# A change to a kernel

A Trainium2 kernel in raw Bass. Each change is traced through the code before it is run; then its result is given, and at the end why.

## The kernel

This version passes the check below. Parts that the changes do not touch are left out, as marked.

~~~python
from contextlib import ExitStack
import numpy as np
import concourse.bass as bass
from concourse import mybir
ds = bass.ds
F32 = mybir.dt.float32
F32R = mybir.dt.float32r
F16 = mybir.dt.float16
U8, I32, U32 = mybir.dt.uint8, mybir.dt.int32, mybir.dt.uint32
ALU = mybir.AluOpType
ACT = mybir.ActivationFunctionType
AX = mybir.AxisListType.X
P = 128
NB, L, D = 4, 512, 512
DC = 256
KC = D // P
LT = L // P
NT = NB * LT
# ... lines 19 to 21 left out
NE, M, TOPK = 32, 192, 8
EPS = 1e-5
# ... lines 24 to 31 left out
UNROLL = 8
HALF = UNROLL // 2
AHEAD = UNROLL - 2
NTILE = -(-(NB * L * TOPK // P + NE - 1) // UNROLL) * UNROLL
NMETA = NTILE + UNROLL
NSTEP = NMETA + 2
PADS = 4
NSLOT, NRAW = 4, 2
SPLIT_AHEAD, LOAD_AHEAD = 2, 3
LOADED = 4 * 16
NKEPT = 3 * LT
FIELDS = 8
CODE, EXPERT, SLOT, DRAIN, LOADS, SPLITS, GO, RLOADS = range(FIELDS)
CODE_BITS = 5
# ... lines 46 to 51 stand in the diff
    n = INTER * D
    t = np.linspace(0.0, NCTRL - 1.0, n, dtype=np.float64)
    i = np.clip(np.floor(t).astype(np.int64), 0, NCTRL - 2)
    t0, ia = t[::P], i[::P]
    ib = np.minimum(ia + 1, NCTRL - 2)
    r = (NCTRL - 1.0) / (n - 1)
    cubic = 0.5 * np.array([[0, -1, 2, -1], [2, 0, -5, 3], [0, 1, 4, -3], [0, 0, -1, 1]], np.float64)
    table = np.zeros((KC, 2, 4, 4, INTER))
    taps = np.zeros((KC, 2, 4, INTER), np.int64)
# ... lines 61 to 86 left out
def build(nc, a):
# ... lines 88 to 94 left out
    with ctx:
        X = ctx.enter_context(nc.sbuf_tensor("X", [P, NT, D], F32))
        ident = ctx.enter_context(nc.sbuf_tensor("ident", [P, P], F32))
        negA = ctx.enter_context(nc.sbuf_tensor("negA", [P, KC, NS], F32))
        kept = ctx.enter_context(nc.sbuf_tensor("kept", [P, 2, NKEPT], F32))
        bank = [ctx.enter_context(nc.psum_tensor(f"bank{i}", [P, 512], F32)) for i in range(8)]
# ... lines 101 to 109 left out
        meta = ctx.enter_context(nc.sbuf_tensor("meta", [1, FIELDS, NMETA], I32))
        idx_all = ctx.enter_context(nc.sbuf_tensor("idx_all", [P, NMETA], I32))
        W = Weights(nc, ctx, a)
        block_c(nc, a, X, ident, kept, bank, meta, idx_all, W, y0_d, y1_d, rows_d, joined)
        block_d(nc, a, X, ident, bank, meta, idx_all, W, rows_d, passed)
def mem(nc, s, block_name):
    def sb(name, shape, dt=F32):
        return s.enter_context(nc.sbuf_tensor(f"{block_name}_{name}", shape, dt))
    def sem(name):
        return s.enter_context(nc.semaphore(f"{block_name}_{name}"))
    return sb, sem
def block_a(nc, a, X, ident, negA, kept, bank, powers, first_coef, words, coef_d, dt_d, dtu_d, y0_d, bc_d, passed):
    with ExitStack() as s:
        sb, sem = mem(nc, s, "A")
# ... lines 124 to 139 left out
        pos, ex, one, ln = (sb(n, [P, KC, L]) for n in ("pos", "ex", "one", "ln"))
# ... lines 141 to 145 left out
        ld_r, r_done, c_ps, c_hi, c_lo, coef_out = (sem(n) for n in ("ld_r", "r_done", "c_ps", "c_hi", "c_lo", "coef_out"))
        ld_in, ld_first, ld_x, ld_qk, ld_w, ld_ctx = (sem(n) for n in ("ld_in", "ld_first", "ld_x", "ld_qk", "ld_w", "ld_ctx"))
        qk_ps, qk_sb = sem("qk_ps"), sem("qk_sb")
        in_ps, conv_seed, conv_step, conv_done, u_done = (sem(n) for n in ("in_ps", "conv_seed", "conv_step", "conv_done", "u_done"))
        ln_step, ln_root, xn_done, xT_ps, xT_sb = (sem(n) for n in ("ln_step", "ln_root", "xn_done", "xT_ps", "xT_sb"))
        e_ps, row_max, att_exp, att_inv, att_done = (sem(n) for n in ("e_ps", "row_max", "att_exp", "att_inv", "att_done"))
        aT_ps, aT_act, aT_dve, o_ps, x1_done = (sem(n) for n in ("aT_ps", "aT_act", "aT_dve", "o_ps", "x1_done"))
        xd_ps, xd_hi, xd_lo, xd_sb, dt_ps, dt_abs, dt_pos = (sem(n) for n in ("xd_ps", "xd_hi", "xd_lo", "xd_sb", "dt_ps", "dt_abs", "dt_pos"))
# ... lines 154 to 499 left out
def ln_tile(v, X, t, mv, rstd, out):
    mean, scale = (c.rearrange("p o -> p o") for c in (mv[:, ds(t, 1), 0], rstd[:, ds(t, 1)]))
    return v.tensor_scalar(out, X[:, ds(t, 1), :].rearrange("p o n -> p (o n)"), mean, scale, ALU.subtract, ALU.mult)
def block_b(nc, a, X, ident, negA, kept, bank, hT_hi, hT_lo, coef, words, powers, coef_d, dt_d, dtu_d, bc_d, y0_d, y1_d, passed, joined):
    with ExitStack() as s:
        sb, sem = mem(nc, s, "B")
# ... lines 506 to 510 left out
        NI, NBC, NR, NDU = 3, 3, 4, KC + 1
# ... lines 512 to 515 left out
        spare = dtu[:, NDU - 1, :]
# ... lines 517 to 529 left out
        stats, root, xn_done, tr, hT_first, hT_done = (sem(n) for n in ("stats", "root", "xn_done", "tr", "hT_first", "hT_done"))
# ... lines 531 to 534 left out
        STEPS = NB * NS
# ... lines 536 to 582 left out
        def _(sp):
# ... lines 584 to 605 left out
            steps = {drive_op(s): (s, True) for s in range(STEPS)}
# ... lines 607 to 828 left out
        def _(v):
# ... lines 830 to 961 left out
            late_sums(EARLY[2 * LT:]).then_inc(stats, 1)
            v.wait_ge(stats, 6)
            for t in EARLY:
                i = v.bn_aggr(late_mv[:, t, :], late_st[:, t, :])
            i.then_inc(stats, 1)
            v.wait_ge(stats, 7)
            v.tensor_scalar(kept[:, 0, :], late_mv[:, :, 1], EPS, None, ALU.add).then_inc(stats, 1)
# ... lines 969 to 972 left out
            v.reciprocal(kept[:, 0, :], kept[:, 0, :]).then_inc(stats, 1)
            v.wait_ge(stats, 9)
            v.scalar_tensor_tensor(out=kept[:, 1, :], in0=late_mv[:, :, 0], scalar=-1.0, in1=kept[:, 0, :], op0=ALU.mult, op1=ALU.mult).then_inc(stats, 1)
# ... lines 976 to 1020 left out
def block_c(nc, a, X, ident, kept, bank, meta, idx_all, W, y0_d, y1_d, rows_d, joined):
    with ExitStack() as s:
        sb, sem = mem(nc, s, "C")
        st, mv, rstd, shift = sb("st", [P, LT, 6]), sb("mv", [P, LT, 2]), sb("rstd", [P, LT]), sb("shift", [P, LT])
        st2, mv2, rstd2, shift2 = sb("st2", [P, NT, 6]), sb("mv2", [P, NT, 2]), sb("rstd2", [P, NT]), sb("shift2", [P, NT])
        spare = [t[:, 2:4, :].rearrange("p s n -> p (s n)").bitcast(F32) for t in (W.gu_hi, W.gu_lo)]
        small = [t[:, 2:4, :].rearrange("p s n -> p (s n)").bitcast(F32) for t in (W.d_hi, W.d_lo)]
# ... lines 1028 to 1065 stand in the diff
        ends_done, endsT_ps, past_done, meta_ps, meta_sb, m_step, hot_done, hot_used, stored = (
            sem(n) for n in ("ends_done", "endsT_ps", "past_done", "meta_ps", "meta_sb", "m_step", "hot_done", "hot_used", "stored"))
# ... lines 1068 to 1074 stand in the diff
            def load_y(b):
                sp.dma_start(y[b % 2], y0_d[b]).then_inc(ld_y[b % 2], 16)
            def store_rows(b):
                sp.wait_ge(row_done, 4 * b + 4)
                sp.dma_start(rows_d[b * L:(b + 1) * L, 0:D].rearrange("(t p) n -> p t n", p=P), row[b % 2][:, :, :]).then_inc(row_out[b % 2], 16)
            def store_share(b):
                sp.wait_ge(share_done, b + 1)
                sp.wait_ge(ids_done, 1)
                sp.dma_start(rows_d[b * L:(b + 1) * L, D:ROW].rearrange("(t p) n -> p t n", p=P), share[:, LT * b:LT * b + LT, :]).then_inc(stored, 16)
            def store_x(b):
# ... lines 1085 to 1097 stand in the diff
            store_x(1)
            store_rows(0)
            sp.wait_ge(W.ld, LOADED)
            W.load(sp, 1, 1)
            sp.wait_ge(ld_c, 16 * len(consts))
# ... lines 1103 to 1110 stand in the diff
            sp.dma_start(rows_d[NB * L:NB * L + PADS * P, D:ROW].rearrange("(t p) n -> p t n", p=P), share[:, NT:NT + PADS, :]).then_inc(stored, 16)
            for b in range(NB):
                store_share(b)
            sp.wait_ge(stored, 16 * (3 + 2 * NB))
            for i in range(2):
                sp.wait_ge(row_out[i], 16 * (NB // 2))
            for e in range(SPLIT_AHEAD, LOAD_AHEAD):
                sp.wait_ge(W.gu_split, e - NRAW + 1)
                sp.wait_ge(W.d_split, e - NRAW + 1)
                W.load(sp, e, e % NRAW)
            sp.wait_ge(W.ld, LOADED * LOAD_AHEAD)
# ... lines 1122 to 1172 stand in the diff
            for t in range(LT):
                i = v.bn_stats(st[:, t, :], X[:, NT - LT + t, :])
            i.then_inc(stats, 1)
            v.wait_ge(stats, 1)
            for t in range(LT):
                i = v.bn_aggr(mv[:, t, :], st[:, t, :])
            i.then_inc(stats, 1)
            v.wait_ge(stats, 2)
            v.tensor_scalar(rstd[:, :], mv[:, :, 1], EPS, None, ALU.add).then_inc(stats, 1)
            v.wait_ge(stats, 3)
            nr, nl = [0], [0]
            def ln_next(i):
                nl[0] += 1
                i.then_inc(ln_step, 1)
                v.wait_ge(ln_step, nl[0])
            def step(i):
                nr[0] += 1
                i.then_inc(r_step, 1)
                v.wait_ge(r_step, nr[0])
# ... lines 1192 to 1195 left out
            def one(t):
                return t[:, :].rearrange("p (t o) -> p t o", o=1).broadcast_to([P, LT, NE])
            def add(b):
                for t in range(LT):
                    v.wait_ge(yT_ps, 4 * b + t + 1)
                    v.tensor_tensor(X[:, LT * b + t, :], bank[t][:, :], X[:, LT * b + t, :], ALU.add).then_inc(x2_done, 1)
            def variance(b):
                for t in range(LT):
                    v.wait_ge(x2_done, 4 * b + t + 1)
                    i = v.bn_stats(st2[:, LT * b + t, :], X[:, LT * b + t, :])
# ... lines 1206 to 1251 stand in the diff
            gate(1)
            add(0)
            variance(0)
            add(1)
            gate(2)
            normal(0)
            variance(1)
            add(2)
            gate(3)
            normal(1)
            variance(2)
# ... lines 1263 to 1274 stand in the diff
            ranked = bank[7][:, :].rearrange("p (t e) -> p t e", t=NT)
            step(v.tensor_scalar(need_i[:, :], total, P - 1.0, None, ALU.add))
            step(v.tensor_scalar(need_s[:, :], need_i[:, :], 7, None, ALU.logical_shift_right))
            step(v.tensor_scalar(need[:, :], need_s[:, :], 1.0, None, ALU.max))
            v.tensor_tensor_scan(ends[:, :], ones_f[:, :], need[:, :], 0.0, ALU.mult, ALU.add).then_inc(ends_done, 1)
            v.wait_ge(ends_done, 1)
# ... lines 1281 to 1309 stand in the diff
            ln_next(v.tensor_scalar(i0, sc, UNROLL - 1.0, None, ALU.add))
            ln_next(v.tensor_scalar(i1, i0, 3, 4, ALU.logical_shift_right, ALU.logical_shift_left))
            ln_next(v.tensor_scalar(meta[:, RLOADS, 1:NMETA], i1[:, 1:NMETA], 16.0, None, ALU.add))
# ... lines 1313 to 1328 stand in the diff
                    q = LT * b + t
                    at, by = (kept[:, 1, q:q + 1], kept[:, 0, q:q + 1]) if b < NB - 1 else (shift[:, t:t + 1], guess[:, t:t + 1])
                    act.activation(z[b][:, t, :], X[:, q, :], ACT.Silu, bias=at, scale=by).then_inc(z_done, 1)
# ... lines 1332 to 1387 stand in the diff
            act.wait_ge(slots_done, 1)
            for t in range(NT):
                if t >= 2:
# ... lines 1391 to 1435 stand in the diff
                    pe.matmul(bank[7][:, t * NE:(t + 1) * NE], before[:, :], chosen[:, t, :], start=t == 0, stop=t == NT - 1)
                    if t < NT - 1:
                        later = chosen[:, t:t + 1, :].broadcast_to([P, NT - 1 - t, NE])
                        pe.matmul(bank[7][:, (t + 1) * NE:NT * NE], ones[:, :], later, start=False, stop=False)
                    mm = pe.matmul(bank[3][:, 0:NE], ones[:, :], chosen[:, t, :], start=t == 0, stop=t == NT - 1)
                mm.then_inc(rank_ps, 1)
# ... lines 1442 to 1473 stand in the diff
            for t in range(NT):
# ... lines 1475 to 1482 stand in the diff
        sb, sem = mem(nc, ctx, "W")
        self.a = a
        self.raw_gu, self.raw_d = sb("raw_gu", [P, NRAW, KC * GUW]), sb("raw_d", [P, NRAW, 2 * D])
        self.gu_hi, self.gu_lo = (sb(f"gu_{h}", [P, NSLOT, KC * GUW], F32R) for h in ("hi", "lo"))
        self.d_hi, self.d_lo = (sb(f"d_{h}", [P, NSLOT, 2 * D], F32R) for h in ("hi", "lo"))
        self.ld, self.gu_hi_done, self.d_hi_done, self.gu_split, self.d_split, self.cleared = (sem(n) for n in ("ld", "gu_hi_done", "d_hi_done", "gu_split", "d_split", "cleared"))
    def clear(self, v, first):
        return v.memset(self.d_hi[0:P - MR, first:first + 2, D:2 * D].bitcast(F32), 0.0)
# ... lines 1491 to 1495 left out
    def slot(t, i):
        return t[:, ds(i, 1), :].rearrange("p o n -> p (o n)")
    def piece(self, sp, e, i, n):
        raw, name, half = (self.raw_gu, "wgu", KC * GUW // 2) if n < 2 else (self.raw_d, "wd", D)
        cols = slice(n % 2 * half, n % 2 * half + half)
        sp.dma_start(self.slot(raw, i)[:, cols], self.a[name][ds(e, 1), :, cols].rearrange("o p n -> p (o n)")).then_inc(self.ld, 16)
# ... lines 1502 to 1504 left out
def block_d(nc, a, X, ident, bank, meta, idx_all, W, rows_d, passed):
    with ExitStack() as s:
        sb, sem = mem(nc, s, "D")
# ... lines 1508 to 1516 left out
        tokens_done, spans_ps, d_step, drains_done = (sem(n) for n in ("tokens_done", "spans_ps", "d_step", "drains_done"))
        pT, piT, pgu, py = bank[0], [bank[1], bank[7]], [bank[2], bank[3]], [bank[4], bank[5]]
        ld_rows = [sem(f"ld_rows{i}") for i in range(UNROLL)]
        added = [sem(f"added{i}") for i in range(4)]
        indexed = sem("indexed")
        xT_ps, xT_first, xT_sb, gu_ps, sil_done, inner_done, iT_ps, iT_first, iT_sb, y_ps, y_sb = (
            sem(n) for n in ("xT_ps", "xT_first", "xT_sb", "gu_ps", "sil_done", "inner_done", "iT_ps", "iT_first", "iT_sb", "y_ps", "y_sb"))
        block = s.enter_context(nc.Block())
        slot = W.slot
# ... lines 1526 to 1536 left out
        def _(sp):
# ... lines 1538 to 1540 left out
            with sp.Fori(0, NTILE // UNROLL) as q:
                with sp.If(field(sp, GO, q * UNROLL, 1) > 0):
                    fetch(sp, loads, LOADS, q * UNROLL)
                    to_load = [held(sp, r, 1) for r in loads]
                    for i in range(UNROLL):
                        t = q * UNROLL + i
                        with sp.If(to_load[i] > 0):
                            e = field(sp, EXPERT, t, NE - 1 - LOAD_AHEAD)
                            sp.wait_ge(W.gu_split, e + (LOAD_AHEAD - NRAW + 1))
                            sp.sem_inc(passed)
                            sp.wait_ge(W.d_split, e + (LOAD_AHEAD - NRAW + 1))
                            sp.sem_inc(passed)
                            raw = ring(sp, e, LOAD_AHEAD, NRAW)
                            for n in range(4):
                                sp.wait_ge(W.ld, (e + LOAD_AHEAD) * LOADED + 16 * n)
# ... lines 1556 to 1563 left out
        def _(pe):
            def turn_rows(i):
                for k in range(KC):
                    mm = pe.transpose(pT[:, k * P:(k + 1) * P], rows[i][:, k * P:(k + 1) * P], ident[:, :])
                mm.then_inc(xT_ps, 1)
# ... lines 1569 to 1610 left out
            with pe.Fori(0, NTILE // UNROLL) as q:
                with pe.If(held(pe, go, 1) > 0):
# ... lines 1613 to 1617 left out
                    for i in range(UNROLL):
# ... lines 1619 to 1630 left out
                        first, last = slice(0, P), slice(P, 2 * P)
# ... lines 1632 to 1640 left out
        def _(act):
# ... lines 1642 to 1647 left out
            def split_gate_up(e1):
                act.wait_ge(W.ld, (e1 + SPLIT_AHEAD) * LOADED)
                act.sem_inc(passed)
                raw, buf = ring(act, e1, SPLIT_AHEAD - 1, NRAW), ring(act, e1, SPLIT_AHEAD - 1, NSLOT)
                act.activation(slot(W.gu_hi, buf), slot(W.raw_gu, raw), ACT.Copy).then_inc(W.gu_hi_done, 1)
            def split_down(e1):
                raw, buf = ring(act, e1, SPLIT_AHEAD - 1, NRAW), ring(act, e1, SPLIT_AHEAD - 1, NSLOT)
                W.split_down_hi(act, raw, buf).then_inc(W.d_hi_done, 1)
# ... lines 1656 to 1683 left out
        def _(v):
            def weigh(tile, i, row, col):
# ... lines 1686 to 1688 left out
                def twice(t):
# ... lines 1690 to 1709 left out
            def step(i):
                nd[0] += 1
                i.then_inc(d_step, 1)
                v.wait_ge(d_step, nd[0])
# ... lines 1714 to 1734 left out
            with v.Fori(0, NTILE // HALF) as q:
                with v.If((held(v, codes[0], CODE_GU * SECOND * SECOND - 1) & CODE_GO) > 0):
                    code = [held(v, r, CODE_GU * SECOND * SECOND - 1) for r in codes]
                    for i in range(HALF):
                        t = q * HALF + i
                        with v.If(code[i] > CODE_GU * SECOND - 1):
                            e1 = v.snap((code[i] >> (GU_BITS + SECOND_BITS)) & (SECOND - 1), min_val=1, max_val=NE - SPLIT_AHEAD)
                            raw, buf = ring(v, e1, SPLIT_AHEAD - 1, NRAW), ring(v, e1, SPLIT_AHEAD - 1, NSLOT)
                            v.wait_ge(W.d_hi_done, e1 + SPLIT_AHEAD)
                            v.sem_inc(passed)
                            v.tensor_tensor(slot(W.d_lo, buf), slot(W.raw_d, raw), slot(W.d_hi, buf), ALU.subtract).then_inc(W.d_split, 1)
                        with v.If((code[i] & (CODE_GU * (SECOND - 1))) > 0):
                            e1 = v.snap((code[i] >> GU_BITS) & (SECOND - 1), min_val=1, max_val=NE - SPLIT_AHEAD)
                            raw, buf = ring(v, e1, SPLIT_AHEAD - 1, NRAW), ring(v, e1, SPLIT_AHEAD - 1, NSLOT)
                            v.wait_ge(W.gu_hi_done, e1 + SPLIT_AHEAD)
                            v.sem_inc(passed)
                            v.tensor_tensor(slot(W.gu_lo, buf), slot(W.raw_gu, raw), slot(W.gu_hi, buf), ALU.subtract).then_inc(W.gu_split, 1)
# ... lines 1752 to 1757 left out
        def _(g):
# ... lines 1759 to 1774 left out
            fetch(g, drains, DRAIN, 0)
            with g.Fori(0, NTILE // UNROLL) as q:
                with g.If(held(g, go, 1) > 0):
                    to_drain = [held(g, r, 1) for r in drains]
                    for i in range(UNROLL):
# ... lines 1780 to 1782 left out
                        if i == HALF:
                            fetch(g, drains, DRAIN, q * UNROLL + UNROLL)
# ... lines 1785 to 1799 left out
def kernel(**inputs):
# ... lines 1801 to 1817 left out
    tiles = np.arange(NMETA, dtype=np.float32)
    arrays = {
# ... lines 1820 to 1830 left out
        "taps_gate": windows(x["L0_ffn_gate_cp"]), "taps_up": windows(x["L0_ffn_up_cp"]),
        "taps_down": windows(x["L0_ffn_down_cp"]).reshape(-1, D, 4).transpose(0, 2, 1).reshape(-1, INTER),
        "gk": chunked(x["L1_ffn_gate_kernel"]),
        "wgu": gu, "wd": down,
        "tok": np.arange(1, NB * L + 1, dtype=np.float32).reshape(NT, P).T[:, None, :] * np.array([1, 2], np.float32)[:, None],
# ... lines 1836 to 1842 stand in the diff
    }
    nc = bacc.Bacc("TRN2", target_bir_lowering=False, num_devices=1)
    a, sent = {}, {}
    for name, v in arrays.items():
        sent[f"in_{name}"] = np.ascontiguousarray(v)
        a[name] = nc.dram_tensor(f"in_{name}", v.shape, mybir.dt.from_np(v.dtype), kind="ExternalInput").ap()
    a["out"] = nc.dram_tensor("out_x", (NB * L + PADS * P, D), F32, kind="ExternalOutput").ap()
    build(nc, a)
    return run(nc, [sent], core_ids=[0]).results[0]["out_x"][:NB * L].reshape(NB, L, D)
~~~

## The check

Each version is built for the chip and then run in the instruction-level simulator with its race detector on. The run must end, and the outputs must be finite and agree with the reference within bounds. A version can fail by a data race, a semaphore race, a deadlock, NaN or inf, wrong values, a read of memory that it has not written, or a refusal by the build. The simulator fills memory that was never written with NaN and refuses most reads of bytes that still belong to an earlier tile.

## Change 1, to the kernel above

~~~diff
--- before.py
+++ after.py
@@ -46,6 +46,7 @@
 CODE_SHARE = 1 << CODE_BITS
 SECOND_BITS = CODE_BITS + 1
 SECOND = 1 << SECOND_BITS
+TAKEN = 1 << 15
 RSQRT_SEED = float(0x5F3759DF)
 CODE_GO, CODE_GU, GU_BITS = CODE_SHARE, 2 * CODE_SHARE, CODE_BITS + 1
 def spline_constants():
@@ -1028,38 +1029,46 @@
         z = [sb(f"z{i}", [P, LT, L])[:, :, :] for i in range(2)] + [small[n].rearrange("p (t l) -> p t l", t=LT) for n in (1, 0)]
         y = [t[:, 0:LT * L].rearrange("p (t l) -> p t l", t=LT) for t in spare]
         HOT_END = LT * L + TOPK * NSTEP // 2
-        hot_t = [t[:, LT * L:HOT_END].bitcast(F16).rearrange("p (k n) -> p k n", k=TOPK) for t in spare]
+        HOT_V = TOPK // 2
+        hot_t = [t[:, LT * L:HOT_END].bitcast(F16) for t in spare]
+        hot_tv = [t[:, 0:HOT_V * NSTEP].rearrange("p (n k) -> p n k", k=HOT_V) for t in hot_t]
+        hot_ta = [t[:, HOT_V * NSTEP:TOPK * NSTEP].rearrange("p (k n) -> p k n", n=NSTEP) for t in hot_t]
         tau, past = (spare[0][0:NE, HOT_END + n * NMETA:HOT_END + (n + 1) * NMETA] for n in range(2))
         tau0 = spare[1][0:1, HOT_END:HOT_END + NMETA]
-        ev, sc, dd, f0, f1, i0, i1 = (small[0][0:1, n * NMETA:(n + 1) * NMETA] for n in range(7))
-        i0, i1 = i0.bitcast(I32), i1.bitcast(I32)
+        ev, sc, dd, n0, n1, i0, i1 = (small[0][0:1, n * NMETA:(n + 1) * NMETA] for n in range(7))
+        n0, n1, i0, i1 = (t.bitcast(I32) for t in (n0, n1, i0, i1))
         row = [sb(f"row{i}", [P, LT, D]) for i in range(2)]
         share = sb("share", [P, NT + PADS, NE + 1])
         gk, hT = sb("gk", [P, KC, NE]), sb("hT", [P, LT, D])
+        per_row, eps = sb("per_row", [P, P]), sb("eps", [P, 1])
         before, ones, ones_f = sb("before", [P, P], F16), sb("ones", [P, P], F16), sb("ones_f", [P, NE])
         pad, tok, padm, tok_id = sb("pad", [P, D]), sb("tok", [P, 2, NT]), sb("padm", [P, NMETA]), sb("tok_id", [P, NT + PADS], I32)
         neg_tf, twice = sb("neg_tf", [P, NT * TOPK]), sb("twice", [P, NMETA])
         guess, part = sb("guess", [P, LT]), sb("part", [P, LT])
         iota_s, iota_t = sb("iota_s", [P, P], F16), sb("iota_t", [P, NSTEP], F16)
-        lg, ex, pr, rest = (sb(n, [P, LT, NE]) for n in ("logit", "expo", "prob", "rest"))
-        mx, sm, inv, tsum, tinv = (sb(n, [P, LT]) for n in ("mx", "sm", "inv", "tsum", "tinv"))
+        lg, ex = ([sb(f"{n}{b}", [P, LT, NE]) for b in range(NB)] for n in ("logit", "expo"))
+        rest = sb("rest", [P, LT, NE])
+        mx, tsum, tinv = (sb(n, [P, LT]) for n in ("mx", "tsum", "tinv"))
         top, top_place = sb("top", [P, LT, TOPK]), sb("top_place", [P, NT, TOPK])
         chosen, place = sb("chosen", [P, NT, NE], F16), sb("place", [P, NT, NE])
         need_i, need_s = sb("need_i", [P, NE], I32), sb("need_s", [P, NE], I32)
         need, ends, base = sb("need", [P, NE]), sb("ends", [P, NE]), sb("base", [P, NE])
         slot_i, slot_s, slot_t = (sb(n, [P, NT * TOPK], I32) for n in ("slot_i", "slot_s", "slot_t"))
-        sf, tf = sb("sf", [P, NT * TOPK]), sb("tf", [P, NT * TOPK])
-        hot_s = [sb(f"hot_s{i}", [P, TOPK, P], F16) for i in range(2)]
-        HOT_V = 2
+        sf, tf = (sb(n, [P, NT, TOPK], F16) for n in ("sf", "tf"))
+        hot_s = [sb(f"hot_s{i}", [P, P, TOPK], F16) for i in range(2)]
+        free = [z[i].rearrange("p t l -> p (t l)").bitcast(F16) for i in range(2)]
+        wide_s = free[0][:, 0:P * TOPK].rearrange("p (n k) -> p n k", k=TOPK)
+        wide_t = free[0][:, P * TOPK:P * TOPK + NSTEP * HOT_V].rearrange("p (n k) -> p n k", k=HOT_V)
+        same = [free[1][:, i * P * TOPK:(i + 1) * P * TOPK].rearrange("p (n k) -> p n k", k=TOPK) for i in range(2)]
         padded = sb("padded", [P, NMETA])
+        steps = sb("steps", [P, NMETA + 1])
         ends_c, need_c = sb("ends_c", [NE, 1]), sb("need_c", [NE, 1])
-        lgT = sb("lgT", [NE, L])
-        ids_done, lgT_done = sem("ids_done"), sem("lgT_done")
+        ids_done, ld_gk, mean_ps, gk_done = (sem(n) for n in ("ids_done", "ld_gk", "mean_ps", "gk_done"))
         slots_done, hot_a_done = sem("slots_done"), sem("hot_a_done")
         ld_y, ld_c = [sem(f"ld_y{i}") for i in range(2)], sem("ld_c")
-        stats, z_done, g0_done, g_done, yT_ps, x2_done = (sem(n) for n in ("stats", "z_done", "g0_done", "g_done", "yT_ps", "x2_done"))
-        ln_step, ln_var, ln_rooted, ln_done, row_done, h_ps, h_sb, lgT_ps, lg_ps = (
-            sem(n) for n in ("ln_step", "ln_var", "ln_rooted", "ln_done", "row_done", "h_ps", "h_sb", "lgT_ps", "lg_ps"))
+        stats, z_done, g_done, yT_ps, x2_done = (sem(n) for n in ("stats", "z_done", "g_done", "yT_ps", "x2_done"))
+        ln_step, ln_var, ln_rooted, ln_done, row_done, h_ps, h_sb, lg_ps = (
+            sem(n) for n in ("ln_step", "ln_var", "ln_rooted", "ln_done", "row_done", "h_ps", "h_sb", "lg_ps"))
         r_step, r_in, r_exp, chosen_done, share_done, rank_ps = (
             sem(n) for n in ("r_step", "r_in", "r_exp", "chosen_done", "share_done", "rank_ps"))
         row_out = [sem(f"row_out{i}") for i in range(2)]
@@ -1068,7 +1077,7 @@
         block = s.enter_context(nc.Block())
         out = a["out"]
         blank = pad[:, :].rearrange("p (o n) -> p o n", o=1).broadcast_to([P, PADS, D])
-        consts = ((gk[:, :, :], "gk"), (before[:, :], "before"), (ones[:, :], "ones"), (ones_f[:, :], "ones_f"), (pad[:, :], "pad"), (tok[:, :, :], "tok"),
+        consts = ((before[:, :], "before"), (ones[:, :], "ones"), (ones_f[:, :], "ones_f"), (pad[:, :], "pad"), (tok[:, :, :], "tok"),
                   (padm[:, :], "padm"), (tok_id[:, :], "tok_id"), (iota_s[:, :], "iota_s"), (iota_t[:, :], "iota_t"), (tau, "tau"), (tau0, "tau0"))
         @block.sync
         def _(sp):
@@ -1085,13 +1094,14 @@
                 sp.wait_ge(x2_done, 4 * b + 4)
                 sp.dma_start(out[b * L:(b + 1) * L, :].rearrange("(t p) n -> p t n", p=P), X[:, b * LT:(b + 1) * LT, :]).then_inc(stored, 16)
             load_y(0)
+            sp.dma_start(gk[:, :, :], a["gk"]).then_inc(ld_gk, 16)
             load_y(1)
             W.load(sp, 0, 0)
             for dst, name in consts:
                 sp.dma_start(dst, a[name]).then_inc(ld_c, 16)
-            sp.wait_ge(g0_done, 1)
+            sp.wait_ge(g_done, 1)
             load_y(2)
-            sp.wait_ge(g_done, 1)
+            sp.wait_ge(g_done, 2)
             sp.wait_ge(joined, 16 * NB)
             load_y(3)
             store_x(0)
@@ -1103,8 +1113,8 @@
             sp.dma_start(out[NB * L:NB * L + PADS * P, :].rearrange("(t p) n -> p t n", p=P), blank).then_inc(stored, 16)
             store_rows(1)
             store_x(2)
+            store_x(3)
             store_rows(2)
-            store_x(3)
             store_rows(3)
             sp.dma_start(rows_d[NB * L:NB * L + PADS * P, 0:D].rearrange("(t p) n -> p t n", p=P), blank).then_inc(stored, 16)
             sp.wait_ge(ids_done, 1)
@@ -1122,51 +1132,56 @@
         @block.gpsimd
         def _(g):
             W.clear(g, 0).then_inc(W.cleared, 1)
+            g.memset(per_row[:, :], 1.0 / D)
+            g.memset(eps[:, :], EPS)
+            g.memset(meta[:, DRAIN, :], 0)
+            g.memset(meta[:, SPLITS, NMETA - 1:NMETA], 0)
             g.memset(share[:, NT:NT + PADS, :], 0.0).then_inc(m_step, 1)
             g.wait_ge(m_step, 1)
             g.wait_ge(ld_y[0], 16)
             g.dma_start(y0_d[NB - 1], y1_d[NB - 1], accum_op=ALU.add, max_dma_last_dim=4 * KC * L).then_inc(joined, 16)
+            def each(t, n, k):
+                return t.rearrange("p (n o) -> p n o", o=1).broadcast_to([P, n, k])
+            g.wait_ge(W.gu_hi_done, 1)
+            g.tensor_tensor(W.slot(W.gu_lo, 0), W.slot(W.raw_gu, 0), W.slot(W.gu_hi, 0), ALU.subtract).then_inc(W.gu_split, 1)
             g.wait_ge(ld_c, 16 * len(consts))
             g.tensor_copy(share[:, :, NE:NE + 1].bitcast(I32), tok_id[:, :].rearrange("p (t o) -> p t o", o=1)).then_inc(ids_done, 1)
-            g.wait_ge(W.gu_hi_done, 1)
-            g.wait_ge(x2_done, LT + 1)
-            g.tensor_tensor(W.slot(W.gu_lo, 0), W.slot(W.raw_gu, 0), W.slot(W.gu_hi, 0), ALU.subtract).then_inc(W.gu_split, 1)
             g.wait_ge(W.d_hi_done, 1)
-            g.wait_ge(x2_done, 2 * LT + 1)
+            g.wait_ge(g_done, 3)
             g.tensor_tensor(W.slot(W.d_lo, 0), W.slot(W.raw_d, 0), W.slot(W.d_hi, 0), ALU.subtract).then_inc(W.d_split, 1)
+            g.wait_ge(yT_ps, 2 * LT)
+            g.tensor_copy(wide_s[:, :, :], each(iota_s[:, :], P, TOPK))
+            g.tensor_copy(wide_t[:, :, :], each(iota_t[:, :], NSTEP, HOT_V)).then_inc(ids_done, 1)
             n = [1]
             def step(i):
                 n[0] += 1
                 i.then_inc(m_step, 1)
                 g.wait_ge(m_step, n[0])
+            g.wait_ge(past_done, 1)
+            g.tensor_scalar(past, tau, ends_c[:, 0:1], None, ALU.is_ge).then_inc(past_done, 1)
             g.wait_ge(meta_sb, 2)
             step(g.tensor_tensor(dd, tau0, sc, ALU.subtract))
             step(g.tensor_scalar(meta[:, EXPERT, :], ev, float(NE - 1), None, ALU.min))
             step(g.tensor_scalar(meta[:, GO, :], ev, float(NE), None, ALU.is_lt))
-            step(g.tensor_scalar(f0, dd, 0.0, None, ALU.is_equal))
-            step(g.tensor_scalar(meta[:, DRAIN, :], ev, 0.0, None, ALU.mult))
-            step(g.tensor_scalar(f1, ev, float(NE - 1 - LOAD_AHEAD), None, ALU.is_le))
-            step(g.tensor_tensor(f1, f1, f0, ALU.mult))
-            step(g.tensor_scalar(meta[:, LOADS, :], f1, 0.0, None, ALU.add))
-            step(g.tensor_scalar(f1, ev, float(NE - 1 - SPLIT_AHEAD), None, ALU.is_le))
-            step(g.tensor_tensor(f1, f1, f0, ALU.mult))
-            step(g.tensor_scalar(dd, ev, 1.0, None, ALU.add))
-            step(g.tensor_tensor(dd, dd, f1, ALU.mult))
-            step(g.tensor_scalar(f1, dd, float(SECOND), None, ALU.mult))
-            step(g.tensor_scalar(f0, dd, 1.0, None, ALU.mult))
-            step(g.tensor_tensor(f0[:, 1:NMETA], f1[:, 0:NMETA - 1], f0[:, 1:NMETA], ALU.add))
-            step(g.tensor_scalar(meta[:, SPLITS, 0:NMETA - 1], f0[:, 1:NMETA], 0.0, None, ALU.add))
-            step(g.tensor_scalar(meta[:, SPLITS, NMETA - 1:NMETA], f0[:, NMETA - 1:NMETA], 0.0, None, ALU.add))
-            step(g.tensor_scalar(f0, ev, float(NE - 1), None, ALU.min))
-            step(g.tensor_scalar(f1, dd, float(CODE_GU), None, ALU.mult))
-            step(g.tensor_tensor(f0[:, 1:NMETA], f1[:, 0:NMETA - 1], f0[:, 1:NMETA], ALU.add))
-            step(g.tensor_scalar(f1, f1, float(SECOND), None, ALU.mult))
-            step(g.tensor_tensor(f0[:, 3:NMETA], f1[:, 0:NMETA - 3], f0[:, 3:NMETA], ALU.add))
-            rounds = f0[:, 1:NTILE + 1].rearrange("p (r t) -> p r t", t=UNROLL)
-            step(g.tensor_scalar(f1, ev, float(NE), float(CODE_GO), ALU.is_lt, ALU.mult))
-            first = f1[:, 0:NTILE].rearrange("p (r t) -> p r t", t=UNROLL)[:, :, 0:1]
+            step(g.tensor_scalar(n0, dd, 0.0, None, ALU.is_equal))
+            step(g.tensor_scalar(n1, ev, float(NE - 1 - LOAD_AHEAD), None, ALU.is_le))
+            step(g.tensor_tensor(meta[:, LOADS, :], n1, n0, ALU.mult))
+            step(g.tensor_scalar(n1, ev, float(NE - 1 - SPLIT_AHEAD), None, ALU.is_le))
+            step(g.tensor_tensor(n1, n1, n0, ALU.mult))
+            step(g.tensor_scalar(n0, ev, 1.0, None, ALU.add))
+            step(g.tensor_tensor(n0, n0, n1, ALU.mult))
+            step(g.tensor_scalar(n1, n0, SECOND, None, ALU.mult))
+            step(g.tensor_tensor(meta[:, SPLITS, 0:NMETA - 1], n1[:, 0:NMETA - 1], n0[:, 1:NMETA], ALU.add))
+            code = meta[:, CODE, :]
+            step(g.tensor_scalar(code, ev, float(NE - 1), None, ALU.min))
+            step(g.tensor_scalar(n1, n0, CODE_GU, None, ALU.mult))
+            step(g.tensor_tensor(code[:, 1:NMETA], n1[:, 0:NMETA - 1], code[:, 1:NMETA], ALU.add))
+            step(g.tensor_scalar(n1, n1, SECOND, None, ALU.mult))
+            step(g.tensor_tensor(code[:, 3:NMETA], n1[:, 0:NMETA - 3], code[:, 3:NMETA], ALU.add))
+            rounds = code[:, 1:NTILE + 1].rearrange("p (r t) -> p r t", t=UNROLL)
+            step(g.tensor_scalar(n1, ev, float(NE), float(CODE_GO), ALU.is_lt, ALU.mult))
+            first = n1[:, 0:NTILE].rearrange("p (r t) -> p r t", t=UNROLL)[:, :, 0:1]
             step(g.tensor_tensor(rounds, rounds, first.broadcast_to([1, NTILE // UNROLL, UNROLL]), ALU.add))
-            step(g.tensor_scalar(meta[:, CODE, :], f0, 0.0, None, ALU.add))
             g.wait_ge(joined, 16 * NB)
         @block.vector
         def _(v):
@@ -1206,46 +1221,45 @@
                 ln_next(i)
                 for t in range(LT):
                     i = v.bn_aggr(mv2[:, LT * b + t, :], st2[:, LT * b + t, :])
-                ln_next(i)
-                q = slice(LT * b, LT * b + LT)
-                v.tensor_scalar(rstd2[:, q], mv2[:, q, 1], EPS, None, ALU.add).then_inc(ln_var, 1)
+                i.then_inc(ln_var, 1)
             def normal(b):
                 q = slice(LT * b, LT * b + LT)
                 v.wait_ge(ln_rooted, b + 1)
                 ln_next(v.reciprocal(rstd2[:, q], rstd2[:, q]))
                 v.scalar_tensor_tensor(out=shift2[:, q], in0=mv2[:, q, 0], scalar=-1.0, in1=rstd2[:, q], op0=ALU.mult, op1=ALU.mult).then_inc(ln_done, 1)
             def route(b):
-                v.wait_ge(lg_ps, b + 1)
-                logits = bank[6][:, b % 2 * P:b % 2 * P + P].rearrange("p (t e) -> p t e", t=LT)
+                v.wait_ge(lg_ps, LT * b + LT)
+                logits = bank[6][:, b * P:b * P + P].rearrange("p (t e) -> p t e", t=LT)
                 step(v.tensor_reduce(mx[:, :], logits, AX, ALU.max))
-                v.tensor_tensor(lg[:, :, :], logits, one(mx), ALU.subtract).then_inc(r_in, 1)
+                v.tensor_tensor(lg[b][:, :, :], logits, one(mx), ALU.subtract).then_inc(r_in, 1)
             def choose(b):
                 q = slice(LT * b, LT * b + LT)
                 v.wait_ge(r_exp, b + 1)
-                step(v.tensor_reduce(sm[:, :], ex[:, :, :], AX, ALU.add))
-                step(v.reciprocal(inv[:, :], sm[:, :]))
-                step(v.tensor_tensor(pr[:, :, :], ex[:, :, :], one(inv), ALU.mult))
                 for t in range(LT):
-                    i = v.max(top[:, t, :], pr[:, t, :])
+                    i = v.max(top[:, t, :], ex[b][:, t, :])
                 step(i)
                 for t in range(LT):
-                    i = v.match_replace(rest[:, t, :], top[:, t, :], pr[:, t, :], -1.0)
+                    i = v.match_replace(rest[:, t, :], top[:, t, :], ex[b][:, t, :], -1.0)
                 step(i)
                 v.tensor_scalar(chosen[:, q, :], rest[:, :, :], 0.0, None, ALU.is_lt).then_inc(chosen_done, 1)
+                step(v.tensor_reduce(tsum[:, :], top[:, :, :], AX, ALU.add))
+                step(v.reciprocal(tinv[:, :], tsum[:, :]))
                 v.wait_ge(chosen_done, b + 1)
-                step(v.tensor_tensor(rest[:, :, :], chosen[:, q, :], pr[:, :, :], ALU.mult))
-                step(v.tensor_reduce(tsum[:, :], rest[:, :, :], AX, ALU.add))
-                step(v.reciprocal(tinv[:, :], tsum[:, :]))
+                step(v.tensor_tensor(rest[:, :, :], chosen[:, q, :], ex[b][:, :, :], ALU.mult))
                 v.tensor_tensor(share[:, q, 0:NE], rest[:, :, :], one(tinv), ALU.mult).then_inc(share_done, 1)
             def gate(b):
                 v.wait_ge(z_done, 4 * b + 4)
                 v.wait_ge(ld_y[b % 2], 16 * (b // 2) + 16)
-                v.tensor_tensor(z[b], y[b % 2], z[b], ALU.mult).then_inc(g_done if b else g0_done, 1)
+                v.tensor_tensor(z[b], y[b % 2], z[b], ALU.mult).then_inc(g_done, 1)
             seed = guess[:, :].bitcast(I32)
             step(v.tensor_scalar(seed, rstd[:, :].bitcast(I32), 1, None, ALU.logical_shift_right))
             step(v.tensor_scalar(seed, seed, -1.0, RSQRT_SEED, ALU.mult, ALU.add))
             closer()
             closer()
+            v.wait_ge(ld_gk, 16)
+            v.wait_ge(mean_ps, 1)
+            v.scalar_tensor_tensor(out=gk[:, :, :], in0=bank[7][:, 0:NE].rearrange("p (o e) -> p o e", o=1).broadcast_to([P, KC, NE]), scalar=-1.0,
+                                   in1=gk[:, :, :], op0=ALU.mult, op1=ALU.add).then_inc(gk_done, 1)
             gate(0)
             closer()
             v.scalar_tensor_tensor(out=shift[:, :], in0=mv[:, :, 0], scalar=-1.0, in1=guess[:, :], op0=ALU.mult, op1=ALU.mult).then_inc(stats, 1)
@@ -1263,12 +1277,14 @@
             add(3)
             normal(2)
             variance(3)
-            route(0)
+            for b in range(NB - 1):
+                route(b)
             normal(3)
             choose(0)
-            for b in range(1, NB):
-                route(b)
-                choose(b)
+            choose(1)
+            route(3)
+            choose(2)
+            choose(3)
             v.wait_ge(ld_c, 16 * len(consts))
             v.wait_ge(rank_ps, NB)
             total = bank[3][:, 0:NE]
@@ -1281,29 +1297,26 @@
             step(v.tensor_tensor(base[:, :], ends[:, :], need[:, :], ALU.subtract))
             step(v.tensor_scalar(base[:, :], base[:, :], float(P), 1.0, ALU.mult, ALU.add))
             step(v.tensor_tensor(place[:, :, :], ranked, base[:, :].rearrange("p (o e) -> p o e", o=1).broadcast_to([P, NT, NE]), ALU.add))
-            v.wait_ge(endsT_ps, 1)
-            v.tensor_copy(need_c[:, :], bank[1][0:NE, 0:1])
-            step(v.tensor_copy(ends_c[:, :], bank[0][0:NE, 0:1]))
-            v.tensor_scalar(past, tau, ends_c[:, 0:1], None, ALU.is_ge).then_inc(past_done, 1)
-            step(v.tensor_tensor(place[:, :, :], place[:, :, :], chosen[:, :, :], ALU.mult))
             for t in range(NT):
                 i = v.max(top_place[:, t, :], place[:, t, :])
             step(i)
-            step(v.tensor_scalar(slot_i[:, :], top_place[:, :, :].rearrange("p t k -> p (t k)"), -1.0, None, ALU.add))
+            step(v.tensor_scalar(slot_i[:, :], top_place[:, :, :].rearrange("p t k -> p (t k)"), -1.0 - TAKEN, None, ALU.add))
             v.tensor_scalar(slot_s[:, :], slot_i[:, :], P - 1, None, ALU.bitwise_and)
             step(v.tensor_scalar(slot_t[:, :], slot_i[:, :], 7, None, ALU.logical_shift_right))
-            v.tensor_copy(sf[:, :], slot_s[:, :])
-            step(v.tensor_copy(tf[:, :], slot_t[:, :]))
+            v.tensor_copy(sf[:, :, :].rearrange("p t k -> p (t k)"), slot_s[:, :])
             v.tensor_scalar(neg_tf[:, :], slot_t[:, :], -1.0, 0.5, ALU.mult, ALU.add).then_inc(slots_done, 1)
+            step(v.tensor_copy(tf[:, :, :].rearrange("p t k -> p (t k)"), slot_t[:, :]))
+            v.wait_ge(ids_done, 2)
+            def over(t, n):
+                return t.rearrange("p (o k) -> p o k", o=1).broadcast_to([P, n, t.shape[-1]])
             for t in range(NT):
+                nr[0] += 1
+                v.tensor_tensor(same[t % 2][:, :, :], wide_s[:, :, :], over(sf[:, t, :], P), ALU.is_equal).then_inc(r_step, 1)
                 if t >= 2:
                     v.wait_ge(hot_used, t - 1)
-                for k in range(TOPK):
-                    j = t * TOPK + k
-                    i = v.tensor_scalar(hot_s[t % 2][:, k, :], iota_s[:, :], sf[:, j:j + 1], tok[:, int(k < HOT_V), t:t + 1], ALU.is_equal, ALU.mult)
-                    if k < HOT_V:
-                        v.tensor_scalar(hot_t[t % 2][:, k, :], iota_t[:, :], tf[:, j:j + 1], None, ALU.is_ge)
-                i.then_inc(hot_done, 1)
+                v.tensor_tensor(hot_tv[t % 2], wide_t[:, :, :], over(tf[:, t, 0:HOT_V], NSTEP), ALU.is_ge)
+                v.wait_ge(r_step, nr[0])
+                v.tensor_scalar(hot_s[t % 2][:, :, :], same[t % 2][:, :, :], tok[:, 0, t:t + 1], None, ALU.mult).then_inc(hot_done, 1)
             v.wait_ge(meta_sb, 2)
             ln_next(v.tensor_copy(i0, ev))
             ln_next(v.tensor_scalar(meta[:, SLOT, :], i0, NSLOT - 1, None, ALU.bitwise_and))
@@ -1313,16 +1326,18 @@
             ln_next(v.tensor_copy(meta[:, RLOADS, 0:1], i1[:, NMETA - 1:NMETA]))
             v.wait_ge(hot_used, NT)
             halves = place[:, 0:NMETA // NE + 1, :].rearrange("p t e -> p (t e)")[:, 0:NMETA]
-            step(v.tensor_copy(padded[:, :], bank[4][:, 0:NMETA]))
-            step(v.tensor_tensor(twice[:, :], bank[4][:, 1:NMETA + 1], padded[:, :], ALU.subtract))
+            step(v.tensor_copy(steps[:, :], bank[4][:, 0:NMETA + 1]))
+            step(v.scalar_tensor_tensor(out=steps[:, :], in0=bank[5][:, 0:NMETA + 1], scalar=2.0, in1=steps[:, :], op0=ALU.mult, op1=ALU.add))
+            step(v.tensor_tensor(twice[:, :], steps[:, 1:NMETA + 1], steps[:, 0:NMETA], ALU.subtract))
             v.tensor_scalar(halves, twice[:, :], 0.5, -1.0, ALU.mult, ALU.add)
             step(v.scalar_tensor_tensor(out=padded[:, :], in0=twice[:, :], scalar=0.0, in1=padm[:, :], op0=ALU.is_equal, op1=ALU.mult))
             v.tensor_tensor(idx_all[:, :], halves, padded[:, :], ALU.add)
         @block.scalar
         def _(act):
-            def split(e):
+            def split_gate_up(e):
                 act.wait_ge(W.ld, LOADED * (e + 1))
                 act.activation(W.slot(W.gu_hi, e), W.slot(W.raw_gu, e), ACT.Copy).then_inc(W.gu_hi_done, 1)
+            def split_down(e):
                 W.split_down_hi(act, e, e).then_inc(W.d_hi_done, 1)
             def silu(b):
                 for t in range(LT):
@@ -1332,56 +1347,53 @@
             def sqrt(b):
                 act.wait_ge(ln_var, b + 1)
                 q = slice(LT * b, LT * b + LT)
-                act.activation(rstd2[:, q], rstd2[:, q], ACT.Sqrt).then_inc(ln_rooted, 1)
+                act.activation(rstd2[:, q], mv2[:, q, 1], ACT.Sqrt, bias=eps[:, 0:1]).then_inc(ln_rooted, 1)
             def rows(b):
                 act.wait_ge(ln_done, b + 1)
                 if b >= 2:
                     act.wait_ge(row_out[b % 2], 16 * (b // 2))
-                    act.wait_ge(h_ps, LT * (b - 1))
                 for t in range(LT):
                     q = LT * b + t
                     act.activation(row[b % 2][:, t, :], X[:, q, :], ACT.Identity, bias=shift2[:, q:q + 1], scale=rstd2[:, q:q + 1]).then_inc(row_done, 1)
             def hidden(b):
-                if b:
-                    act.wait_ge(lgT_ps, b)
                 for t in range(LT):
+                    if b:
+                        act.wait_ge(lg_ps, LT * (b - 1) + t + 1)
                     act.wait_ge(h_ps, LT * b + t + 1)
                     act.activation(hT[:, t, :], bank[4 + t % 2][:, :], ACT.Copy).then_inc(h_sb, 1)
-            def logits(b):
-                act.wait_ge(lgT_ps, b + 1)
-                if b:
-                    act.wait_ge(lg_ps, b)
-                act.activation(lgT[:, :], bank[7 if b == 0 else b - 1][0:NE, :], ACT.Copy).then_inc(lgT_done, 1)
             def expo(b):
                 act.wait_ge(r_in, b + 1)
-                act.activation(ex[:, :, :], lg[:, :, :], ACT.Exp).then_inc(r_exp, 1)
+                act.wait_ge(ln_done, b + 1)
+                for t in range(LT):
+                    i = act.activation(ex[b][:, t, :], lg[b][:, t, :], ACT.Exp, scale=rstd2[:, LT * b + t:LT * b + t + 1])
+                i.then_inc(r_exp, 1)
             silu(0)
             silu(1)
             silu(2)
             act.wait_ge(stats, 4)
             silu(3)
-            split(0)
+            split_gate_up(0)
+            act.wait_ge(m_step, 1)
+            hidden(0)
+            split_down(0)
             sqrt(0)
+            hidden(1)
             rows(0)
             sqrt(1)
-            hidden(0)
+            hidden(2)
             rows(1)
             sqrt(2)
-            logits(0)
-            hidden(1)
+            hidden(3)
+            sqrt(3)
+            for b in range(NB):
+                expo(b)
             rows(2)
-            sqrt(3)
-            expo(0)
-            logits(1)
-            hidden(2)
+            split_gate_up(1)
+            split_down(1)
             rows(3)
-            expo(1)
-            logits(2)
-            hidden(3)
-            expo(2)
-            logits(3)
-            expo(3)
-            split(1)
+            act.wait_ge(endsT_ps, 1)
+            act.activation(need_c[:, :], bank[1][0:NE, 0:1], ACT.Copy)
+            act.activation(ends_c[:, :], bank[0][0:NE, 0:1], ACT.Copy).then_inc(past_done, 1)
             act.wait_ge(meta_ps, 1)
             act.activation(ev, bank[2][0:1, 0:NMETA], ACT.Copy).then_inc(meta_sb, 1)
             act.activation(sc, bank[3][0:1, 0:NMETA], ACT.Copy).then_inc(meta_sb, 1)
@@ -1391,45 +1403,38 @@
                     act.wait_ge(hot_used, t - 1)
                 for k in range(HOT_V, TOPK):
                     j = t * TOPK + k
-                    i = act.activation(hot_t[t % 2][:, k, :], iota_t[:, :], ACT.Sign, bias=neg_tf[:, j:j + 1])
+                    i = act.activation(hot_ta[t % 2][:, k - HOT_V, :], iota_t[:, :], ACT.Sign, bias=neg_tf[:, j:j + 1])
                 i.then_inc(hot_a_done, 1)
         @block.tensor
         def _(pe):
             def turn_y(b):
-                if b:
-                    pe.wait_ge(g_done, b)
-                else:
-                    pe.wait_ge(g0_done, 1)
+                pe.wait_ge(g_done, b + 1)
                 for t in range(LT):
                     if b:
                         pe.wait_ge(x2_done, LT * (b - 1) + t + 1)
                     for k in range(KC):
                         mm = pe.transpose(bank[t][:, k * P:(k + 1) * P], z[b][:, k, t * P:(t + 1) * P], ident[:, :])
                     mm.then_inc(yT_ps, 1)
-            def turn_rows(b):
+            def turn_x(b, t):
+                pe.wait_ge(x2_done, LT * b + t + 1)
+                if b or t >= 2:
+                    pe.wait_ge(h_sb, LT * b + t - 1)
+                for k in range(KC):
+                    mm = pe.transpose(bank[4 + t % 2][:, k * P:(k + 1) * P], X[:, LT * b + t, k * P:(k + 1) * P], ident[:, :])
+                mm.then_inc(h_ps, 1)
+            def logits(b, t):
+                pe.wait_ge(h_sb, LT * b + t + 1)
+                for k in range(KC):
+                    mm = pe.matmul(bank[6][:, b * P + t * NE:b * P + (t + 1) * NE], hT[:, t, k * P:(k + 1) * P], gk[:, k, :],
+                                   start=k == 0, stop=k == KC - 1)
+                mm.then_inc(lg_ps, 1)
+            def batch(b):
+                turn_x(b, 0)
+                turn_x(b, 1)
                 for t in range(LT):
-                    pe.wait_ge(row_done, LT * b + t + 1)
-                    if t >= 2:
-                        pe.wait_ge(h_sb, LT * b + t - 1)
-                    elif b:
-                        pe.wait_ge(h_sb, LT * b)
-                    for k in range(KC):
-                        mm = pe.transpose(bank[4 + t % 2][:, k * P:(k + 1) * P], row[b % 2][:, t, k * P:(k + 1) * P], ident[:, :])
-                    mm.then_inc(h_ps, 1)
-            def logits(b):
-                pe.wait_ge(h_sb, LT * b + LT)
-                if b:
-                    pe.wait_ge(x2_done, NT)
-                for k in range(KC):
-                    mm = pe.matmul(bank[7 if b == 0 else b - 1][0:NE, :], gk[:, k, :], hT[:, :, k * P:(k + 1) * P], start=k == 0, stop=k == KC - 1)
-                mm.then_inc(lgT_ps, 1)
-            def logits_back(b):
-                if b >= 2:
-                    pe.wait_ge(r_in, b - 1)
-                pe.wait_ge(lgT_done, b + 1)
-                for t in range(LT):
-                    mm = pe.transpose(bank[6][:, b % 2 * P + t * NE:b % 2 * P + (t + 1) * NE], lgT[:, t * P:(t + 1) * P], ident[0:NE, 0:NE])
-                mm.then_inc(lg_ps, 1)
+                    logits(b, t)
+                    if t + 2 < LT:
+                        turn_x(b, t + 2)
             def ranks(b):
                 pe.wait_ge(chosen_done, b + 1)
                 for t in range(LT * b, LT * b + LT):
@@ -1442,32 +1447,28 @@
             def keep_busy(n):
                 for i in range(n):
                     pe.matmul(bank[5][:, 0:P], ident[:, :], ident[:, :], start=True, stop=True)
+            pe.wait_ge(ld_gk, 16)
+            pe.wait_ge(m_step, 1)
+            for k in range(KC):
+                mm = pe.matmul(bank[7][:, 0:NE], per_row[:, :], gk[:, k, :], start=k == 0, stop=k == KC - 1)
+            mm.then_inc(mean_ps, 1)
             turn_y(0)
             turn_y(1)
             keep_busy(8)
+            pe.wait_ge(gk_done, 1)
+            batch(0)
+            batch(1)
             turn_y(2)
-            turn_rows(0)
+            batch(2)
             turn_y(3)
+            batch(3)
             pe.wait_ge(ld_c, 16 * len(consts))
-            logits(0)
-            turn_rows(1)
-            logits_back(0)
-            logits(1)
-            turn_rows(2)
-            logits_back(1)
-            ranks(0)
-            logits(2)
-            turn_rows(3)
-            logits_back(2)
-            ranks(1)
-            logits(3)
-            logits_back(3)
-            ranks(2)
-            ranks(3)
+            for b in range(NB):
+                ranks(b)
             pe.wait_ge(ends_done, 1)
             pe.transpose(bank[0][0:NE, 0:P], ends[:, :], ident[:, :])
             pe.transpose(bank[1][0:NE, 0:P], need[:, :], ident[:, :]).then_inc(endsT_ps, 1)
-            pe.wait_ge(past_done, 1)
+            pe.wait_ge(past_done, 2)
             pe.matmul(bank[2][0:1, 0:NMETA], ones_f[0:NE, 0:1], past, start=True, stop=True)
             pe.matmul(bank[3][0:1, 0:NMETA], need_c[:, :], past, start=True, stop=True).then_inc(meta_ps, 1)
             pe.wait_ge(h_sb, NT)
@@ -1475,8 +1476,9 @@
                 pe.wait_ge(hot_done, t + 1)
                 pe.wait_ge(hot_a_done, t + 1)
                 for k in range(TOPK):
-                    mm = pe.matmul(bank[4][:, 0:NSTEP], hot_s[t % 2][:, k, :], hot_t[t % 2][:, k, :],
-                                   start=t == 0 and k == 0, stop=t == NT - 1 and k == TOPK - 1)
+                    tiles = hot_tv[t % 2][:, :, k] if k < HOT_V else hot_ta[t % 2][:, k - HOT_V, :]
+                    mm = pe.matmul(bank[5 if k < HOT_V else 4][:, 0:NSTEP], hot_s[t % 2][:, :, k], tiles,
+                                   start=t == 0 and k % HOT_V == 0, stop=t == NT - 1 and k % HOT_V == HOT_V - 1)
                 mm.then_inc(hot_used, 1)
 class Weights:
     def __init__(self, nc, ctx, a):
@@ -1836,7 +1838,7 @@
         "tok_id": np.arange(NB * L + PADS * P, dtype=np.int32).reshape(NT + PADS, P).T,
         "padm": NB * L + 1 + np.arange(P, dtype=np.float32)[:, None] + P * (np.arange(NMETA, dtype=np.float32) % PADS)[None],
         "iota_s": np.tile(np.arange(P, dtype=np.float16), (P, 1)), "iota_t": np.tile(np.arange(-1, NSTEP - 1, dtype=np.float16), (P, 1)),
-        "before": np.triu(np.ones((P, P), np.float16), 1), "ones": np.ones((P, P), np.float16), "ones_f": np.ones((P, NE), np.float32),
+        "before": np.triu(np.ones((P, P), np.float16), 1) + np.float16(TAKEN) * np.eye(P, dtype=np.float16), "ones": np.ones((P, P), np.float16), "ones_f": np.ones((P, NE), np.float32),
         "pad": np.zeros((P, D), np.float32),
         "tau": np.tile(tiles, (NE, 1)), "tau0": tiles[None],
         "ident": np.eye(P, dtype=np.float32), "table": table, "select": select, "powers": powers, "masks": masks.view(np.int32),
~~~

### Trace

1. Hunks. (a) `TAKEN` = 32768. (b) Buffers: `hot_tv`/`hot_ta` split `hot_t`; int `n0`, `n1`; `per_row`, `eps`, `steps`; `lg`, `ex` per batch; F16 `sf`, `tf`; `wide_s`, `wide_t` alias `z[0]`, `same` aliases `z[1]`; semaphores `ld_gk`, `mean_ps`, `gk_done` added, `g0_done` merged into `g_done`. (c) Sync: `gk` on `ld_gk`, waits renumbered, `store_x(3)` earlier. (d) GpSimd: four memsets, splits moved, wide copies, `past`, integer meta. (e) Vector: `route`, `choose`, centring of `gk`, one-hot building, `steps`. (f) Scalar: `eps` bias, `hidden`, `expo`, reorder, `need_c`/`ends_c` copies. (g) Tensor: mean matmul in bank 7, `turn_x`, `logits` into bank 6, one-hot sums in banks 4 and 5. (h) `before` gains a diagonal.

2. Sizes. NTILE = ceil(159/8)*8 = 160, NMETA 168, NSTEP 170, HOT_V 4. `hot_t` holds 680 fp32 = 1360 F16, split 680 + 680. `free[0]` holds 4096 F16 and needs 1024 + 680; `same` needs 2048. All fit. SBUF growth is about 3 KiB from `lg`/`ex` plus 1.2 KiB, against `lgT`, `pr` and halved `sf`/`tf`; the total cannot be formed.

3. Memsets on GpSimd. Only the last carries `then_inc(m_step, 1)`. Tensor waits `m_step` 1 before reading `per_row`, Scalar before the first `sqrt`. The Trainium skill, PSUM page, calls the GpSimd queue strict FIFO; each core finishes its share in order, so the last completion covers the earlier memsets. `meta[:, SPLITS, 167]` becomes 0; the old value was `f1[166] + dd[167]`, zero since at most 159 tiles are used and `ev` is 32 there.

4. `g_done` now counts 1..4. Sync waits 1 before `load_y(2)` into `y[0]`, 2 before `load_y(3)`; `turn_y(b)` waits b+1. Consistent.

5. Bank 7. Mean matmul increments `mean_ps`; Vector reads it and rewrites `gk` in place, `gk_done`; Tensor waits `gk_done` before `batch(0)` and hence before `ranks`. Closed. Mathematically x·(gk − column mean) = (x − mean)·gk, scaled by `rstd2` in `expo` after `ln_done` b+1. The max shift commutes with a positive scale.

6. Deadlock? Tensor: turn_y 0, 1, batch 0, 1, turn_y 2, batch 2, turn_y 3, batch 3. Vector: add0, variance0, add1, gate2, normal0, variance1, add2, gate3, normal1, variance2, add3, normal2, variance3. Scalar: hidden0, sqrt0, hidden1, rows0, sqrt1, hidden2, rows1, sqrt2, hidden3, sqrt3. `add(2)` needs turn_y(2), behind batch(1), needing hidden(1), behind sqrt(0), needing variance(0): earlier. `add(3)` needs batch(2), hidden(2), sqrt(1), variance(1): earlier. `normal(2)` needs sqrt(2) after rows(1), `ln_done` 2: earlier. hidden(3) needs nothing of Vector beyond `x2_done` 13..16. `silu(3)` writes `z[3]` = `small[0]` after `stats` 4, posted before `gate(1)`. No cycle among these.

7. Banks 4 and 5 in `turn_x`. Tile n = 4b+t waits `h_sb` n−1, the copy of tile n−2 from the same bank: n=2 waits 1, n=4 waits 3, n=15 waits 14. `hT[:, t]` reuse waits `lg_ps` 4(b−1)+t+1. `keep_busy` writes bank 5 before `turn_x(0, 1)`, in matmul order. Both hold.

8. Bank 6. `route(b)` reads columns 128b.. after `lg_ps` 4b+4, while `logits(3, t)` writes columns 384..511 of the same bank, all 128 partitions. The Trainium skill, PSUM page, states that a TensorE write and a VectorE read in one bank and quadrant collide even at disjoint columns. Is `route(0)` ordered against `batch(3)`? Vector reaches `route(0)` after `add(3)`, `normal(2)`, `variance(3)`. `normal(2)` waits `ln_rooted` 3, sqrt(2), which precedes `hidden(3)` on Scalar. `variance(3)` waits only on Vector's own semaphores. `route(0)` waits `lg_ps` 4, `route(1)` 8, `route(2)` 12. None reaches 16.

9. The reverse direction: `logits(3, t)` waits only `h_sb` 13+t, from `hidden(3)`, which waits `lg_ps` 9+t and `h_ps` 13+t. The old `pe.wait_ge(r_in, b - 1)` left with `logits_back`; no Tensor or `hidden` line waits on `r_in`. `route(0..2)` and `logits(3, ·)` are therefore unordered on bank 6, and both start shortly after `add(3)`. `normal(3)` comes after these routes, so it gives no order.

10. Does the passing code define this as tolerated? There `route(0)` read `bank[6][:, 0:128]` after `lg_ps` 1, and `logits_back(1)` wrote columns 128..255 with a wait on `r_in` only `if b >= 2`. Its `lgT_done` 2 came from Scalar `logits(1)`, issued after `expo(0)`, which waited `r_in` 1, the last read of `route(0)`. Likewise `logits(2)` followed `expo(1)`. So the passing version kept bank 6 exclusive through Scalar's order; the new order moves every `expo` after `hidden(3)` and loses that chain. This is a new PSUM bank conflict.

11. Accumulation in bank 6: each (b, t) group runs k = 0..3 contiguously; `start` clears bits, not data, so earlier logits survive.

12. GpSimd splits. `gu_lo` slot 0 and `d_lo` slot 0 are disjoint from slots 2:4 used as spare. `wide_*` overwrite `z[0]` after `yT_ps` 8; `same` overwrites `z[1]` after `ids_done` 2, which follows it. `ids_done` 1 then 2 come from one engine in order. GpSimd's `tensor_tensor` on I32 with `mult` and mixed-dtype `tensor_scalar` pass through builder checks not printed here.

13. `past_done`: Scalar posts 1 after both copies, GpSimd posts 2 after waiting 1; Tensor waits 2. Scalar reads banks 0 and 1 after `endsT_ps`; Vector's last reads there were `add(3)`. Scalar order: rows(3) needs `row_out[1]` 16, `split_gate_up(1)` needs `W.ld` 128, both issued early. `ev`.. overwrite `z[3]` after all `turn_y`.

14. `TAKEN`: a chosen entry ranks 32768 + rank + base, base below 20481; unchosen stays below 20481 + 2048 < 32768. 32768 is exact in F16, sums exact in fp32. `slot_i` subtracts 32769. `sf` ≤ 127, `tf` ≤ 159 are exact in F16; token values ≤ 2048 likewise.

15. One-hot loop. `hot_done` follows the `hot_tv` write in queue order; reuse waits `hot_used` t−1. `same[t % 2]` is rewritten at t+2 with no wait on its reader at t, a same-engine write-after-read, though the `r_step` wait at t+1 sits between. Groups: bank 5 starts at k=0, bank 4 at k=4, t=0. `steps` = bank 4 + 2·bank 5; Sign steps by 2, `is_ge` by 1, so `twice` = 2·token. `steps` reads 169 ≤ 170 columns.

16. Weighing. Values, counts and waits agree in steps 2–7 and 11–15. The fault is steps 8–10: Vector's reads of bank 6 in `route(0)`..`route(2)` have no order against `logits(3, t)` writing the same bank, an order the earlier code did provide. The bytes are disjoint, so it shows only as a bank conflict. A build refusal of the new GpSimd integer forms is possible but rests on unseen checks. The forecast is a data race on bank 6.

Verdict before the run: it fails with a data race (chance of passing: 36 in 100).

### Result

The version failed with a data race.

~~~text
PsumBankConflict: PSUM bank conflict (core 0): DVE READ(bank6) and the earlier PE WRITE(bank6) both use PSUM bank 6, partitions 0-31, and nothing orders them: the earlier instruction is PE instruction #2516 and engine DVE is only synchronized with PE instructions through #2488.
Prior Instruction I-8610 :  PE Matmult out=[dt.float32@bank6_set+448:[[512, 128], [1, 32]]] in=[dt.float32@C_gk_set+96:[[128, 128], [1, 32]], dt.float32@C_hT_set+1408:[[2048, 128], [1, 128]]] start_tensor_calc=False stop_tensor_calc=True tile_size=(128, 128) tile_position=(0, 0)  update:S[C_lg_ps]++1
Current Instruction I-7890 : DVE TensorReduce wait:S[C_lg_ps]>=4 out=[dt.float32@C_mx_set:[[4, 128], [1, 4]]] in=[dt.float32@bank6_set:[[512, 128], [32, 4], [1, 32]]] op=AluOpType.max axis=AxisListType.X  update:S[C_r_step]++1
~~~

## Trying a fix

Steps 8 to 10 found it. PE #2516 writes offset 448 = 3·128 + 2·32, so `logits(3, 2)` at k = 3; DVE's `lg_ps` >= 4 read is `route(0)`, synchronized only through #2488, 28 instructions earlier, `turn_y(3)`'s end. Batch 3 needs another bank.

~~~diff
--- before.py
+++ after.py
@@ -1230,5 +1230,5 @@
             def route(b):
                 v.wait_ge(lg_ps, LT * b + LT)
-                logits = bank[6][:, b * P:b * P + P].rearrange("p (t e) -> p t e", t=LT)
+                logits = bank[6 if b < NB - 1 else 0][:, b * P:b * P + P].rearrange("p (t e) -> p t e", t=LT)
                 step(v.tensor_reduce(mx[:, :], logits, AX, ALU.max))
                 v.tensor_tensor(lg[b][:, :, :], logits, one(mx), ALU.subtract).then_inc(r_in, 1)
@@ -1426,5 +1426,5 @@
                 pe.wait_ge(h_sb, LT * b + t + 1)
                 for k in range(KC):
-                    mm = pe.matmul(bank[6][:, b * P + t * NE:b * P + (t + 1) * NE], hT[:, t, k * P:(k + 1) * P], gk[:, k, :],
+                    mm = pe.matmul(bank[6 if b < NB - 1 else 0][:, b * P + t * NE:b * P + (t + 1) * NE], hT[:, t, k * P:(k + 1) * P], gk[:, k, :],
                                    start=k == 0, stop=k == KC - 1)
                 mm.then_inc(lg_ps, 1)
~~~

Bank 6 ends with batch 2, which precedes `turn_y(3)`; `add(3)` waits for that before `route(0)`. Bank 0 is free: `turn_x(3, 0)` waits `x2_done` 13, after `add(3)` read it, and the `ends` transpose waits `ends_done`, after `route(3)`. No wait or space is added, so no cycle. The remaining risk is a later fault that this stop hid: a race in the one-hot or metadata code, or wrong values from it. Chance of passing: 77 in 100.

The patched version failed with a data race.

~~~text
RaceCondition: Single-core race (core 0)
WRITE(C_mx) without proper synchronization with prior op READ(C_mx) which is DVE instruction #969, but this WRITE is only synchronized with DVE instructions through #968.
Prior Instruction I-7892 : DVE TensorTensor wait:S[C_r_step]>=12 out=[dt.float32@C_logit0_set:[[128, 128], [1, 128]]] in=[dt.float32@bank6_set:[[512, 128], [1, 128]], dt.float32@C_mx_set:[[4, 128], [1, 4], [0, 32]]] op=AluOpType.subtract  update:S[C_r_in]++1
Current Instruction I-7894 : DVE TensorReduce wait:S[C_lg_ps]>=8 out=[dt.float32@C_mx_set:[[4, 128], [1, 4]]] in=[dt.float32@bank6_set+128:[[512, 128], [32, 4], [1, 32]]] op=AluOpType.max axis=AxisListType.X  update:S[C_r_step]++1
~~~

### A second try, on top of the first

The bank 6 conflict is gone; the first try's cause held, and a fault it hid now shows. In `route(0)`, DVE #969 (I-7892) reads `mx` to form `lg[0]` and posts `r_in`. `route(1)`'s reduce (I-7894, `lg_ps` >= 8, offset 128) then overwrites `mx`, with DVE synchronized only through #968, the reduce that `step` waited for. The change's loop `for b in range(NB - 1): route(b)` set this off: before it, `choose(b)` with its `step` waits stood between two routes. The repair is to wait for the previous reader before `mx` is written, in `route(1)` and `route(2)` alike; its own `r_in` increment says exactly that. In `choose`, each reuse of `top`, `rest`, `tsum` and `tinv` follows a later `step`; `same[t % 2]` is covered by the `r_step` wait at t - 1. Those lines need nothing.

~~~diff
--- before.py
+++ after.py
@@ -1230,4 +1230,6 @@
             def route(b):
                 v.wait_ge(lg_ps, LT * b + LT)
+                if b:
+                    v.wait_ge(r_in, b)
                 logits = bank[6 if b < NB - 1 else 0][:, b * P:b * P + P].rearrange("p (t e) -> p t e", t=LT)
                 step(v.tensor_reduce(mx[:, :], logits, AX, ALU.max))
~~~

`r_in` reaches b when `route(b - 1)` has finished reading `mx`, so the next reduce may write. Only Vector posts `r_in`, in program order and before this wait, so neither a deadlock nor an uncounted earlier increment arises; Scalar's waits keep their counts. The single `mx` stays and no space is added. The remaining risk lies later in code that has not yet been judged: integer metadata, the one-hot sums, the wide aliases, or the output values. Chance of passing: 77 in 100.

The patched version passed the check.

The pass confirms both cures: batch 3's logits in bank 0, and the order before `mx` is rewritten. Neither version was run on a chip. The order is real, but `route(3)` did not need it: it follows `choose(1)`, whose `step` waits already cover the reader. Given up are the single bank for all batches and an unwaited next reduce in `route`; an `mx` per batch would keep that. No other printed line shows the slip.

## Why change 1 failed

The Trainium skill's PSUM page gives the first rule: two engines need an order per bank and quadrant, disjoint columns included. It reports error status 1004 and wrong reads, so a chip would be harmed whenever the two overlap. Scalar's `expo` order gave that order before; `pe.wait_ge(r_in, b - 1)` alone covered the routes only up to `route(b - 2)`.

The second rule is the check's: a compute instruction that rewrites a buffer needs a wait or an explicit drain covering its last reader, even on one engine. No run here shows whether a chip would be harmed by that one.

The trace in hindsight. Steps 8 and 9 decided the first fault, and step 10 rightly named Scalar's `expo` order as the original's protection. Nothing in the trace weighed `mx`, one buffer for three routes now in a row. Step 15 asked that question of `same` and had the answer: the `r_step` wait at t+1 follows the reader at t, so the rewrite at t+2 is guarded. Step 16's forecast of a data race on bank 6 came true, but its "The fault is steps 8–10" left out the one behind it.

Step 14's bound holds with room: `need` totals at most 159 tiles (128 full tiles plus at most 31 for padding and empty experts), so `base` stays at or below 128·158 + 1. Step 12 rested on unprinted builder checks; the runs reached simulation, so the build accepted the GpSimd integer forms, and the patched version's pass covers their values.

To carry over. When a change packs several batches' matmul outputs into one PSUM bank or reorders an engine's queue, check that each access of that bank by one engine is ordered by a semaphore chain against every access by another engine to the same bank and quadrant, disjoint columns included. When it runs calls back to back that others used to separate, check each shared scratch buffer for a wait or an explicit drain, before its next write, that covers its last reader, on one engine too.
